# A change to a kernel

A Trainium2 kernel in raw Bass. Each change is traced through the code before it is run; then its result is given, and at the end why.

## The kernel

This version passes the check below. Parts that the changes do not touch are left out, as marked.

~~~python
from contextlib import ExitStack
import concourse.bass as bass
from concourse import mybir
F32 = mybir.dt.float32
BF16 = mybir.dt.bfloat16
I32 = mybir.dt.int32
ALU = mybir.AluOpType
ACT = mybir.ActivationFunctionType
AX = mybir.AxisListType.X
P = 128
EPS = 1e-5
NEG = -1e30
BAD_ROW = 1 << 20
class Chain:
    def __init__(self, eng, sem):
        self.eng, self.sem, self.n = eng, sem, 0
    def after(self, ins):
        ins.then_inc(self.sem, 1)
        self.n += 1
    def sync(self):
        self.eng.wait_ge(self.sem, self.n)
    def link(self, ins):
        self.after(ins)
        self.sync()
    def restart(self):
        self.sync()
        self.eng.sem_clear(self.sem)
        self.n = 0
def build(nc, d, out, sorted0, sorted1, ydram):
    B, S, C = d["L0_attn_x"].shape
    E = d["L0_ffn_router_w"].shape[0]
    F = d["L1_ffn_w1"].shape[2]
    NK = d["L0_attn_Wk"].shape[0]
    LAT = d["L1_attn_wgq"].shape[1]
    H, LH, HD, W, NL = 16, 8, 8, 32, 64
    T = S // P
    NT = B * T
    FC = F // P
    ROW = C + 2
# ... lines 40 to 42 left out
    NB = S // W
# ... lines 44 to 47 left out
    x_v = d["L0_attn_x"].rearrange("b (t p) c -> p (b t) c", p=P)
# ... lines 49 to 51 left out
    with ctx:
        def sb(name, shape, dt=F32):
            return ctx.enter_context(nc.sbuf_tensor(name, shape, dt))
        def sem(name):
# ... lines 56 to 62 stand in the diff
        mix0 = sb("mix0", [P, 2 * E * C])
        mix0_e = mix0[:, :].rearrange("p (e a c) -> p e a c", e=E, a=2)
        weT, eb_bc = mix0_e[:, :, 0, :], mix0_e[:, :, 1, :]
        pre_row = sb("pre_row", [P, ROW])[:, :]
        ident = sb("ident", [P, P])
        onesb = sb("onesb", [P, 512], BF16)
        lower = sb("lower", [P, P], BF16)
# ... lines 70 to 77 left out
        wqT = sb("wqT", [C, C])
        wkT = sb("wkT", [C, NK * C])
        wvT = sb("wvT", [C, NK, C])
        wog = sb("wog", [C, C])
# ... lines 82 to 95 stand in the diff
        wgq = sb("wgq", [C, LAT])
# ... lines 97 to 114 left out
        gate = sb("gate", [P, 2, NT])
# ... lines 116 to 126 left out
        st_all = sb("st_all", [P, NT, 6])
        mean = sb("mean", [P, NT])
        nq = sb("nq", [P, NT])
        st4 = sb("st4", [P, T, 6])
        mv4 = sb("mv4", [P, T, 2])
        rstd = sb("rstd", [P, NT])
        SPACE = 20620
        arena = sb("arena", [P, SPACE + E * F])
        w1 = arena[:, SPACE:SPACE + E * F].rearrange("p (e f) -> p e f", e=E)
        at, limit = [0], [SPACE]
        def start_views(n=0):
            at[0] = n
        def view(n, parts=P, dt=F32):
            a = arena[0:parts, at[0]:at[0] + n]
            at[0] += n
# ... lines 142 to 152 stand in the diff
        s_chain = sem("s_chain")
# ... lines 154 to 167 stand in the diff
        s_rex = sem("s_rex")
# ... lines 169 to 175 stand in the diff
            eng.sem_inc(s_alone, 1)
# ... lines 177 to 195 stand in the diff
                (raw[:, 5, :], d["L0_attn_Wo"]),
                (raw_r[:, 0, :], d["L0_ffn_router_w"]),
                (raw_r[:, 1, :], d["L1_ffn_gate_w"]),
                (raw_e, d["L0_ffn_expert_w"].rearrange("e o c -> o e c")),
                (raw_b, d["L1_ffn_b1"].rearrange("e (j f) -> (e j) f", f=P)),
# ... lines 201 to 217 stand in the diff
                (wq1[:, :], d["L1_attn_wq"]),
# ... lines 219 to 222 left out
                (wgv[:, :], d["L1_attn_wgv"]),
# ... lines 224 to 231 stand in the diff
            prefill(sorted1, s_pre[1])
        def setup_pool(g):
            ch = Chain(g, s_pool)
# ... lines 235 to 240 stand in the diff
            ch.after(g.memset(row_m[:, :], 1.0))
# ... lines 242 to 278 left out
            g.engine_nop().then_inc(s_const, 1)
        def setup_pe(pe):
# ... lines 281 to 321 stand in the diff
            v.wait_ge(s_const, 3)
            ch.link(v.tensor_reduce(head_m[:, :], block1[:, :].rearrange("p (g h) -> p h g", g=G), AX, ALU.add))
# ... lines 324 to 333 left out
            ch.restart()
        def batch(bt):
# ... lines 336 to 364 stand in the diff
                tiles = [i * 2 * T + t for t in range(2 * T)]
                if layer:
# ... lines 367 to 384 stand in the diff
                ch.link(v.tensor_tensor(rs, rs, rs, ALU.mult))
# ... lines 386 to 413 stand in the diff
            else:
                v.tensor_tensor(lg[:, :, :], src, rb_bc[:, :].unsqueeze(1).to_broadcast([P, NT, E]),
                                ALU.add).then_inc(s_lgu, 1)
# ... lines 417 to 470 stand in the diff
            ch = Chain(v, s_chain)
            nt = NT1 if layer else NT0
            v.wait_ge(s_lgu, layer + 1)
# ... lines 474 to 476 left out
            v.engine_nop().then_inc(s_rt, 1)
# ... lines 478 to 493 left out
            v.engine_nop().then_inc(s_rt, 1)
            v.wait_ge(s_rex, layer + 1)
            ch.link(v.tensor_reduce(den[:, :], ex[:, :, :], AX, ALU.add))
            ch.link(v.reciprocal(gate[:, 0, :], den[:, :]))
            if layer:
                ch.link(v.tensor_tensor(rc[:, :, :], ex[:, :, :], m2[:, :, :], ALU.mult))
# ... lines 500 to 507 stand in the diff
            while step < NT:
# ... lines 509 to 515 left out
            v.engine_nop().then_inc(s_rt, 1)
# ... lines 517 to 543 left out
        def routing_act(act, layer):
            act.wait_ge(s_rt, 3 * layer + 1)
            act.activation(ex[:, :, :], ra[:, :, :], ACT.Exp).then_inc(s_rex, 1)
# ... lines 547 to 557 stand in the diff
                                     in_=xr_all[:, t, :], in_offset=None, bounds_check=dst.shape[0] - 1,
                                     oob_is_err=False).then_inc(s_sc, 16)
# ... lines 560 to 565 left out
        a_uk = view(B * 2 * S)
# ... lines 567 to 580 stand in the diff
        a_bd = view(C)
# ... lines 582 to 598 stand in the diff
        (b_kh, b_g, b_gs, b_gt, b_gts, b_st, b_bd, b_out, b_ve, b_sq, b_rl, b_on, b_oTp, b_oTs, b_wo, b_w, b_xu) = (
            sem(n) for n in ("b_kh b_g b_gs b_gt b_gts b_st b_bd b_out b_ve b_sq b_rl b_on b_oTp b_oTs b_wo "
# ... lines 601 to 605 left out
        g_wl = [sem(f"g_wl{r}") for r in range(2)]
# ... lines 607 to 630 stand in the diff
                sp.wait_ge(g_idr, g - 1)
            sp.dma_start(g_x[g % 2], sorted0.rearrange("(n p) c -> p n c", p=P)[:, 4 * g:4 * g + 4, :]).then_inc(
                g_ld[g % 2], 16)
            if g >= 2:
                sp.wait_ge(g_yr, g)
            for j in range(4):
                e = sp.value_load(expert[0:1, 0, 4 * g + j:4 * g + j + 1], min_val=0, max_val=E - 1)
                sp.dma_start(g_w[g % 2][:, j, :, :].rearrange("p a c -> p (a c)"),
                             mix0_e[:, bass.ds(e, 1), :, :].rearrange("p o a c -> p (o a c)")).then_inc(
                    g_wl[g % 2], 16)
        def before(grp):
# ... lines 642 to 693 left out
                    bounds_check=ydram.shape[0] - 1, oob_is_err=False).then_inc(g_sc[r], 16)
# ... lines 695 to 709 stand in the diff
                pe.wait_ge(a_sqr, b + 1)
# ... lines 711 to 765 left out
        def state_pe(pe, three, two, one, grp):
# ... lines 767 to 785 left out
            if two:
# ... lines 787 to 795 stand in the diff
                group_pe_transposes(pe, grp)
# ... lines 797 to 805 stand in the diff
                pe.wait_ge(b_kh, b + 1)
                for k in range(NK):
# ... lines 808 to 898 left out
        def state_pool(g, three, two, one, grp):
            if three:
# ... lines 901 to 903 left out
                xb = x_all[:, bass.ds(b * T, T), :]
                g.tensor_tensor(xb, xb, a_w.rearrange("p (t c) -> p t c", t=T), ALU.add).then_inc(b_xu, 1)
            if before(grp):
                group_pool(g, before(grp))
# ... lines 908 to 924 stand in the diff
        f_y = [view(C) for _ in range(RING)]
# ... lines 926 to 1052 left out
        def y0_loads(sp):
            for r in range(2):
                sp.wait_ge(g_sc[r], 64 * (NGR // 2))
# ... lines 1056 to 1059 left out
        start_views()
# ... lines 1061 to 1067 stand in the diff
        c_gk = view(LH * NL).rearrange("p (h n) -> p h n", h=LH)
# ... lines 1069 to 1080 left out
        c_xp = view(2 * NL).rearrange("p (b n) -> p b n", b=2)
# ... lines 1082 to 1084 left out
        order = [n // 4 * 4 + (0, 2, 1, 3)[n % 4] for n in range(HB)]
# ... lines 1086 to 1111 left out
        c_prdy = [sem(f"c_prdy{n}") for n in range(2)]
# ... lines 1113 to 1119 stand in the diff
        def acc(name, bt):
            k = ACC.index(name) % 4
            return psum[:, k, :], c_rdy[k], c_free[k], acc_uses[name, bt[0]] + bt[1] * (2 * len(ACC) // 4)
# ... lines 1123 to 1126 left out
            return psum[:, 6 + u % 2, :], c_ordy[u % 2], c_ofree[u % 2], batch(bt) * 6 + (u // 2 + 1)
# ... lines 1128 to 1135 stand in the diff
# ... lines 1136 to 1146 left out
# ... lines 1147 to 1160 stand in the diff
            def begin(bank):
                o, rdy, free, n = bank
                pe.wait_ge(free, n)
                return o, rdy
# ... lines 1165 to 1181 stand in the diff
# ... lines 1182 to 1186 left out
                else:
                    w = dict(Q=wq1[:, :], K=wk1[:, :], gl=wgate[:, 0, :, :].rearrange("p h e -> p (h e)"),
                             gr=wgate[:, 1, :, :].rearrange("p h e -> p (h e)"))[name]
                    mm = pe.matmul(o, w, xT, start=True, stop=True)
                mm.then_inc(rdy, 1)
            def scores(u):
                o, rdy = begin(acc(f"S{u}", cur))
# ... lines 1194 to 1378 left out
        def attn1_dve(v, prev, cur, nxt):
            ch = Chain(v, s_chain)
            def bank(x):
                o, rdy, free, n = x
# ... lines 1383 to 1391 stand in the diff
                o, free = bank(pt_bank("GK", cur))
                v.tensor_tensor(c_gk[0:LAT, :, :], o[0:LAT, 0:NL].unsqueeze(1).to_broadcast([LAT, LH, NL]),
                                gk_m[:, 0:LH].unsqueeze(2).to_broadcast([LAT, LH, NL]), ALU.mult).then_inc(free, 1)
                v.wait_ge(free, pt_bank("GK", cur)[3] + 1)
                v.sem_inc(c_gkr, 1)
            def joined():
                o, free = bank(acc("remo", prev))
                v.scalar_tensor_tensor(out=c_cb, in0=c_tr, scalar=1.0, in1=o, op0=ALU.add,
                                       op1=ALU.mult).then_inc(free, 1)
                v.wait_ge(free, acc("remo", prev)[3] + 1)
                v.tensor_tensor(c_cb, c_cb, c_lg, ALU.add).then_inc(c_cbr, 1)
            def onto_stream():
                o, free = bank(acc("out", prev))
                xb = x_all[:, bass.ds(batch(prev) * T, T), :]
# ... lines 1406 to 1465 left out
            ch.restart()
# ... lines 1467 to 1473 stand in the diff
            stage(eng, (B - 1, 0), None, None)
        s_ids = sem("s_ids")
        def ids1(g):
            g.wait_ge(s_sc, 16 * NT * 2)
# ... lines 1478 to 1484 left out
# ... lines 1485 to 1491 stand in the diff
# ... lines 1492 to 1495 left out
            for b in range(B):
# ... lines 1497 to 1499 left out
                sp.dma_start(out_v[:, b * T:(b + 1) * T, :], x_all[:, b * T:(b + 1) * T, :]).then_inc(s_out, 16)
            sp.wait_ge(s_out, 16 * B)
        def last_act(act):
            with act.Fori(0, B // Z) as i:
                for r in range(Z):
                    b = i * Z + r
                    act.wait_ge(z_ld[r], (i + 1) * 32)
                    for t in range(T):
                        ins = act.activation(z_y[r][:, 0, t, :], z_y[r][:, 0, t, :], ACT.Copy,
                                             scale=gate[:, 0, bass.ds(b * T + t, 1)])
                    ins.then_inc(z_s, 1)
        def last_dve(v):
            ch = Chain(v, s_chain)
            with v.Fori(0, B // Z) as i:
                for r in range(Z):
                    b = i * Z + r
                    v.wait_ge(z_ld[r], (i + 1) * 32)
                    for t in range(T):
                        n = b * T + t
                        xt = x_all[:, bass.ds(n, 1), :].rearrange("p a c -> p (a c)")
# ... lines 1520 to 1525 left out
                    xb = x_all[:, bass.ds(b * T, T), :]
                    v.tensor_tensor(xb, xb, z_y[r][:, 0, :, :], ALU.add).then_inc(z_x, 1)
                    ch.restart()
# ... lines 1529 to 1546 stand in the diff
            last_sp(sp)
# ... lines 1548 to 1554 stand in the diff
# ... lines 1555 to 1558 left out
# ... lines 1559 to 1632 stand in the diff
# ... lines 1633 to 1636 left out
def kernel(**inputs):
# ... lines 1638 to 1647 left out
    rows = shape[0] * shape[1]
    experts = inputs["L0_ffn_router_w"].shape[0]
    out = nc.dram_tensor("out_0_dram", shape, F32, kind="ExternalOutput").ap()
    sorted0 = nc.dram_tensor("sorted0", (rows + experts * P, shape[2] + 2), F32, kind="Internal").ap()
# ... lines 1652 to 1656 left out
~~~

## The check

Each version is built for the chip and then run in the instruction-level simulator with its race detector on. The run must end, and the outputs must be finite and agree with the reference within bounds. A version can fail by a data race, a semaphore race, a deadlock, NaN or inf, wrong values, a read of memory that it has not written, or a refusal by the build. The simulator fills memory that was never written with NaN and refuses most reads of bytes that still belong to an earlier tile.

## Change 1, to the kernel above

~~~diff
--- before.py
+++ after.py
@@ -56,7 +56,7 @@
             return ctx.enter_context(nc.semaphore(name))
         x_all = sb("x_all", [P, NT, C])
         xr_all = sb("xr_all", [P, NT, ROW])
-        xnT_all = sb("xnT_all", [C, NT * P])
+        xnT_all = sb("xnT_all", [C, B * (W + S)])
         w2 = sb("w2", [P, E * FC, C])
         b1T = sb("b1T", [P, E * FC])
         b2_bc = sb("b2_bc", [P, E, C])
@@ -82,14 +82,13 @@
         woT = sb("woT", [C, C])
         rwT = sb("rwT", [C, 2, E])
         ones_row = sb("ones_row", [1, P])[:, :]
-        bo_bc = sb("bo_bc", [P, C])
         bv_bc = sb("bv_bc", [P, NK, C])
         rb_bc = sb("rb_bc", [P, E])
         lng = sb("lng", [C, 1])
         lnb = sb("lnb", [C, 1])
         bo_row = sb("bo_row", [1, C])
-        bparts = sb("bparts", [1, 3, 3 * C], BF16)
-        b3 = sb("b3", [P, 3 * C], BF16)
+        bparts = sb("bparts", [3, 3, 4 * C], BF16)
+        b3 = sb("b3", [P, 4 * C], BF16)
         wq1 = sb("wq1", [C, C])
         wk1 = sb("wk1", [C, C])
         wv1 = sb("wv1", [C, C])
@@ -142,11 +141,10 @@
             assert at[0] <= limit[0], at[0]
             return a if dt == F32 else a.bitcast(dt)
         psum = ctx.enter_context(nc.psum_tensor("psum", [P, 8, 512], F32))
-        s_x = sem("s_x")
+        s_x = [sem(f"s_x{b}") for b in range(B)]
         s_w = sem("s_w")
         s_w2 = sem("s_w2")
         s_w3 = sem("s_w3")
-        s_b3 = sem("s_b3")
         s_const = sem("s_const")
         s_pool = sem("s_pool")
         s_pre = [sem(f"s_pre{n}") for n in range(2)]
@@ -154,14 +152,15 @@
         s_achain = sem("s_achain")
         s_tr = sem("s_tr")
         s_trc = sem("s_trc")
-        s_split = sem("s_split")
+        s_bp = sem("s_bp")
+        s_setv = sem("s_setv")
+        s_seta = sem("s_seta")
         s_phase = sem("s_phase")
         s_xn = sem("s_xn")
         s_tp = sem("s_tp")
         s_xT = sem("s_xT")
         s_lgu = sem("s_lgu")
         s_lg = sem("s_lg")
-        s_cp = sem("s_cp")
         s_stat = sem("s_stat")
         s_root = sem("s_root")
         s_rt = sem("s_rt")
@@ -169,7 +168,6 @@
         s_rps = sem("s_rps")
         s_slot = sem("s_slot")
         s_sc = sem("s_sc")
-        s_bo = sem("s_bo")
         s_out = sem("s_out")
         s_alone = sem("s_alone")
         def alone(eng):
@@ -177,19 +175,24 @@
         def phase_end(eng, n):
             eng.drain().then_inc(s_phase, 1)
             eng.wait_ge(s_phase, 3 * n)
+        def xnT(b, lo=0, hi=S):
+            return xnT_all[:, b * (W + S) + W + lo:b * (W + S) + W + hi]
         start_views()
         raw = view(6 * C).rearrange("p (n c) -> p n c", n=6)
         raw_e = view(E * C).rearrange("p (n c) -> p n c", n=E)
         raw_r = view(2 * C, parts=E).rearrange("p (n c) -> p n c", n=2)
         raw_b = view(P, parts=E * FC)
-        brow = view(3 * C, parts=1)
-        bres = view(3 * C, parts=1)
+        brow = view(4 * C, parts=3)
+        bres = view(4 * C, parts=3)
         N_W = 15
         def load_list(eng, sem_, pairs):
             for dst, src in pairs:
                 eng.dma_start(dst, src).then_inc(sem_, 16)
-        def setup_loads(sp):
-            load_list(sp, s_w, [
+        def x_loads(sp):
+            for b in range(B):
+                sp.dma_start(x_all[:, b * T:(b + 1) * T, :], x_v[:, b * T:(b + 1) * T, :]).then_inc(s_x[b], 16)
+        def setup_loads(act):
+            load_list(act, s_w, [
                 (raw[:, 0, :], d["L0_attn_Wq"]),
                 (raw[:, 1:3, :], d["L0_attn_Wk"].rearrange("k o c -> o k c")),
                 (raw[:, 3:5, :], d["L0_attn_Wv"].rearrange("k o c -> o k c")),
@@ -201,17 +204,17 @@
                 (lng[:, :], d["L0_attn_ln_g"].rearrange("(c o) -> c o", o=1)),
                 (lnb[:, :], d["L0_attn_ln_b"].rearrange("(c o) -> c o", o=1)),
                 (bo_row[:, :], d["L0_attn_bo"].rearrange("(o c) -> o c", o=1)),
-                (brow[:, 0:C], d["L0_attn_bq"].rearrange("(o c) -> o c", o=1)),
-                (brow[:, C:3 * C], d["L0_attn_bk"].rearrange("(o k) c -> o (k c)", o=1)),
+                (brow[:, 0:C], d["L0_attn_bq"].partition_broadcast(3)),
+                (brow[:, C:3 * C], d["L0_attn_bk"].rearrange("k c -> (k c)").partition_broadcast(3)),
                 (bv_bc[:, :, :], d["L0_attn_bv"].partition_broadcast(P)),
                 (rb_bc[:, :], d["L0_ffn_router_b"].partition_broadcast(P))])
-            for b in range(B):
-                sp.dma_start(x_all[:, b * T:(b + 1) * T, :], x_v[:, b * T:(b + 1) * T, :]).then_inc(s_x, 16)
         N_W2 = 11
         def late_loads(sp):
             def prefill(dst, sem_):
                 v = dst.rearrange("(n p) c -> p n c", p=P)
                 sp.dma_start(v, pre_row.unsqueeze(1).to_broadcast([P, dst.shape[0] // P, ROW])).then_inc(sem_, 16)
+            sp.wait_ge(s_const, 2)
+            prefill(sorted0, s_pre[0])
             load_list(sp, s_w2, [
                 (glr[:, 0, :], d["L1_attn_gate_local_w"].rearrange("h e -> (h e)").partition_broadcast(P)),
                 (glr[:, 1, :], d["L1_attn_gate_remote_w"].rearrange("h e -> (h e)").partition_broadcast(P)),
@@ -224,8 +227,6 @@
                 (rout[:, :], d["L1_attn_r_out_w"]),
                 (wout[:, :], d["L1_attn_w_out"]),
                 (eb_bc, d["L0_ffn_expert_b"].partition_broadcast(P))])
-            sp.wait_ge(s_const, 2)
-            prefill(sorted0, s_pre[0])
             load_list(sp, s_w3, [
                 (w2[:, :, :], d["L1_ffn_w2"].rearrange("e (j f) h -> f (e j) h", f=P)),
                 (b2_bc[:, :, :], d["L1_ffn_b2"].partition_broadcast(P))])
@@ -235,6 +236,8 @@
             ch.after(g.memset(ident[:, :], 0.0))
             ch.after(g.memset(onesb[:, :], 1.0))
             ch.after(g.memset(b3[:, :], 0.0))
+            ch.after(g.memset(ones_row, 1.0))
+            ch.after(g.memset(xnT_all[:, :].rearrange("p (b n) -> p b n", b=B)[:, :, 0:W], 0.0))
             ch.after(g.memset(pre_row, 0.0))
             ch.after(g.memset(block1[:, :], 1.0))
             ch.after(g.memset(bmask[:, :, :], float(S) ** -2))
@@ -281,41 +284,64 @@
             pe.wait_ge(s_const, 2)
             pe.wait_ge(s_w, 16 * N_W)
             for i in range(4):
-                pe.transpose(psum[:, 0, i * C:(i + 1) * C], raw[:, i, :], ident[:, :])
+                pe.transpose(psum[:, 3, i * C:(i + 1) * C], raw[:, i, :], ident[:, :])
+            pe.transpose(psum[:, 7, 0:C], raw[:, 4, :], ident[:, :])
+            pe.transpose(psum[:, 4, C:2 * C], raw[:, 5, :], ident[:, :])
             for i in range(2):
-                mm = pe.transpose(psum[:, 1, i * C:(i + 1) * C], raw[:, 4 + i, :], ident[:, :])
-            for i in range(2):
-                pe.transpose(psum[:, 1, 2 * C + i * E:2 * C + (i + 1) * E], raw_r[:, i, :], ident[0:E, 0:E])
-            mm = pe.transpose(psum[:, 1, 3 * C:3 * C + E * FC], raw_b, ident[0:E * FC, 0:E * FC])
+                pe.transpose(psum[:, 4, 2 * C + i * E:2 * C + (i + 1) * E], raw_r[:, i, :], ident[0:E, 0:E])
+            mm = pe.transpose(psum[:, 4, 3 * C:3 * C + E * FC], raw_b, ident[0:E * FC, 0:E * FC])
             mm.then_inc(s_tr, 1)
             for e in range(E):
-                mm = pe.transpose(psum[:, 2 + e // 4, (e % 4) * C:(e % 4 + 1) * C], raw_e[:, e, :], ident[:, :])
+                mm = pe.transpose(psum[:, 5 + e // 4, (e % 4) * C:(e % 4 + 1) * C], raw_e[:, e, :], ident[:, :])
             mm.then_inc(s_tr, 1)
-            pe.wait_ge(s_trc, 1)
-            pe.matmul(psum[:, 4, 0:C], lnb[:, 0:1].to_broadcast([C, P]), woT[:, :], start=True, stop=False)
-            pe.wait_ge(s_split, 1)
-            pe.matmul(psum[:, 4, 0:C], ones_row, bo_row[:, :], start=False, stop=True).then_inc(s_tr, 1)
+        def setup_pe_bias(pe):
+            pe.wait_ge(s_seta, 2)
+            pe.wait_ge(s_setv, 4)
+            pe.matmul(psum[:, 7, 0:C], lnb[:, 0:1].to_broadcast([C, P]), woT[:, :], start=True, stop=False)
+            pe.matmul(psum[:, 7, 0:C], ones_row, bo_row[:, :], start=False, stop=True).then_inc(s_tr, 1)
+        def setup_act(act):
+            act.wait_ge(s_w, 16 * N_W)
+            act.wait_ge(s_tr, 1)
+            act.activation(rwT[:, :, :].rearrange("p a e -> p (a e)"), psum[:, 4, 2 * C:2 * C + 2 * E],
+                           ACT.Copy).then_inc(s_seta, 1)
+            act.activation(woT[:, :], psum[:, 4, C:2 * C], ACT.Copy).then_inc(s_seta, 1)
+            act.activation(wog[:, :], psum[:, 4, C:2 * C], ACT.Copy, scale=lng[:, 0:1]).then_inc(s_seta, 1)
+            act.activation(b1T[:, :], psum[:, 4, 3 * C:3 * C + E * FC], ACT.Copy).then_inc(s_seta, 1)
+            act.wait_ge(s_tr, 2)
+            act.activation(weT, psum[:, 5:7, :].rearrange("p a (b c) -> p (a b) c", c=C), ACT.Copy).then_inc(s_seta, 1)
+        N_SETA = 5
         def setup_dve(v):
-            ch = Chain(v, s_chain)
-            v.memset(ones_row, 1.0).then_inc(s_split, 1)
-            v.wait_ge(s_w, 16 * N_W)
             v.wait_ge(s_tr, 1)
-            ch.after(v.tensor_tensor(wqT[:, :], psum[:, 0, 0:C], ident[:, :], ALU.add))
-            ch.after(v.tensor_tensor(wkT[:, :].rearrange("p (k c) -> p k c", k=NK),
-                                     psum[:, 0, C:3 * C].rearrange("p (k c) -> p k c", k=NK),
-                                     ident[:, :].unsqueeze(1).to_broadcast([P, NK, C]), ALU.add))
-            ch.after(v.tensor_tensor(wvT[:, 0, :], psum[:, 0, 3 * C:4 * C], ident[:, :], ALU.add))
-            ch.after(v.tensor_tensor(wvT[:, 1, :], psum[:, 1, 0:C], ident[:, :], ALU.add))
-            ch.after(v.tensor_copy(rwT[:, :, :].rearrange("p a e -> p (a e)"), psum[:, 1, 2 * C:2 * C + 2 * E]))
-            ch.after(v.tensor_scalar(wog[:, :], psum[:, 1, C:2 * C], lng[:, 0:1], None, ALU.mult))
-            ch.after(v.tensor_copy(b1T[:, :], psum[:, 1, 3 * C:3 * C + E * FC]))
-            v.tensor_copy(woT[:, :], psum[:, 1, C:2 * C]).then_inc(s_trc, 1)
-            ch.sync()
-            v.wait_ge(s_tr, 2)
-            ch.after(v.tensor_copy(weT, psum[:, 2:4, :].rearrange("p a (b c) -> p (a b) c", c=C)))
+            v.tensor_tensor(wqT[:, :], psum[:, 3, 0:C], ident[:, :], ALU.add).then_inc(s_setv, 1)
+            v.tensor_tensor(wkT[:, :].rearrange("p (k c) -> p k c", k=NK),
+                            psum[:, 3, C:3 * C].rearrange("p (k c) -> p k c", k=NK),
+                            ident[:, :].unsqueeze(1).to_broadcast([P, NK, C]), ALU.add).then_inc(s_setv, 1)
+            v.tensor_tensor(wvT[:, 0, :], psum[:, 3, 3 * C:4 * C], ident[:, :], ALU.add).then_inc(s_setv, 1)
+            v.tensor_tensor(wvT[:, 1, :], psum[:, 7, 0:C], ident[:, :], ALU.add).then_inc(s_setv, 1)
+        def setup_dve_bias(v):
             v.wait_ge(s_tr, 3)
-            v.tensor_copy(bo_bc[:, :], psum[:, 4, 0:C]).then_inc(s_bo, 1)
-            ch.restart()
+            v.tensor_copy(brow[:, 3 * C:4 * C], psum[0:3, 7, 0:C]).then_inc(s_setv, 1)
+        N_SETV = 5
+        def biases_pool(g):
+            g.wait_ge(s_w, 16 * N_W)
+            g.wait_ge(s_setv, N_SETV)
+            g.tensor_copy(bparts[:, 0, :], brow).then_inc(s_bp, 1)
+            g.wait_ge(s_bp, 1)
+            g.tensor_tensor(bres, brow, bparts[:, 0, :], ALU.subtract).then_inc(s_bp, 1)
+            g.wait_ge(s_bp, 2)
+            g.tensor_copy(bparts[:, 1, :], bres).then_inc(s_bp, 1)
+            g.wait_ge(s_bp, 3)
+            g.tensor_tensor(bres, bres, bparts[:, 1, :], ALU.subtract).then_inc(s_bp, 1)
+            g.wait_ge(s_bp, 4)
+            g.tensor_copy(bparts[:, 2, :], bres).then_inc(s_bp, 1)
+            g.wait_ge(s_bp, 5)
+            for k in range(3):
+                g.tensor_scalar(bparts[:, k, :], bparts[:, k, :], ident[0:3, k:k + 1], None, ALU.mult).then_inc(s_bp, 1)
+            g.wait_ge(s_bp, 8)
+            g.tensor_tensor(bparts[:, 0, :], bparts[:, 0, :], bparts[:, 1, :], ALU.add).then_inc(s_bp, 1)
+            g.wait_ge(s_bp, 9)
+            g.tensor_tensor(b3[0:3, :], bparts[:, 0, :], bparts[:, 2, :], ALU.add).then_inc(s_bp, 1)
+        N_BP = 10
         def layer1_dve(v):
             ch = Chain(v, s_chain)
             v.wait_ge(s_w2, 16 * N_W2)
@@ -336,29 +362,19 @@
             return bt[0] + bt[1] * 2
         def two_deep(eng, stage):
             stage(eng, None, (0, 0))
-            with eng.Fori(0, B // 2 - 1) as i:
+            for i in range(B // 2 - 1):
                 stage(eng, (0, i), (1, i))
                 stage(eng, (1, i), (2, i))
             stage(eng, (B - 2, 0), (B - 1, 0))
             stage(eng, (B - 1, 0), None)
-        def biases_dve(v):
-            ch = Chain(v, s_chain)
-            ch.link(v.tensor_copy(bparts[:, 0, :], brow[:, :]))
-            ch.link(v.tensor_tensor(bres[:, :], brow[:, :], bparts[:, 0, :], ALU.subtract))
-            ch.link(v.tensor_copy(bparts[:, 1, :], bres[:, :]))
-            ch.link(v.tensor_tensor(bres[:, :], bres[:, :], bparts[:, 1, :], ALU.subtract))
-            v.tensor_copy(bparts[:, 2, :], bres[:, :]).then_inc(s_split, 1)
-            v.wait_ge(s_split, 2)
-            ch.restart()
         start_views(8200)
-        xns = [view(T * C).rearrange("p (t c) -> p t c", t=T) for _ in range(2)]
-        xns_T = [view(T * P) for _ in range(2)]
         yl = [view(T * C).rearrange("p (t c) -> p t c", t=T) for _ in range(2)]
         s_yl = [sem(f"s_yl{r}") for r in range(2)]
         s_yu = sem("s_yu")
-        s_xT2 = sem("s_xT2")
         s_rn = sem("s_rn")
         NP2 = B // 2
+        def flat(a, n):
+            return a[:, n:n + 1, :].rearrange("p a c -> p (a c)")
         def norm_dve(v, layer):
             def statistics(i):
                 ch = Chain(v, s_chain)
@@ -367,18 +383,19 @@
                     for t, n in enumerate(tiles):
                         if t % T == 0:
                             v.wait_ge(s_yl[t // T], 16 * (i + 1))
-                        xt = x_all[:, bass.ds(n, 1), :].rearrange("p a c -> p (a c)")
+                        xt = flat(x_all, n)
                         ch.after(v.scalar_tensor_tensor(out=xt, in0=yl[t // T][:, t % T, :],
-                                                        scalar=gate[:, 0, bass.ds(n, 1)], in1=xt,
+                                                        scalar=gate[:, 0, n:n + 1], in1=xt,
                                                         op0=ALU.mult, op1=ALU.add))
                     ch.sync()
                     v.sem_inc(s_yu, 2)
-                for n in tiles:
-                    xt = x_all[:, bass.ds(n, 1), :].rearrange("p a c -> p (a c)")
-                    ch.after(v.bn_stats(st_all[:, bass.ds(n, 1), :].rearrange("p a c -> p (a c)"), xt))
+                for t, n in enumerate(tiles):
+                    if not layer and t % T == 0:
+                        v.wait_ge(s_x[n // T], 16)
+                    ch.after(v.bn_stats(flat(st_all, n), flat(x_all, n)))
                 ch.sync()
-                me, qe, mo, qo = (st_all[:, bass.ds(i * 2 * T, 2 * T), k] for k in (1, 2, 4, 5))
-                m, rs, q = (a[:, bass.ds(i * 2 * T, 2 * T)] for a in (mean, rstd, nq))
+                me, qe, mo, qo = (st_all[:, i * 2 * T:(i + 1) * 2 * T, k] for k in (1, 2, 4, 5))
+                m, rs, q = (a[:, i * 2 * T:(i + 1) * 2 * T] for a in (mean, rstd, nq))
                 ch.after(v.tensor_tensor(m, me, mo, ALU.add))
                 ch.after(v.tensor_tensor(rs, me, mo, ALU.subtract))
                 ch.link(v.tensor_tensor(q, qe, qo, ALU.add))
@@ -386,28 +403,30 @@
                 ch.link(v.scalar_tensor_tensor(out=rs, in0=rs, scalar=C / 4.0, in1=q, op0=ALU.mult, op1=ALU.add))
                 v.tensor_scalar(rs, rs, 1.0 / C, EPS, ALU.mult, ALU.add).then_inc(s_stat, 1)
                 ch.restart()
-            def copies(i):
-                for r in range(2):
-                    b = i * 2 + r
-                    v.wait_ge(s_xn, B * layer + b + 1)
-                    v.tensor_copy(xr_all[:, bass.ds(b * T, T), 0:C], xns[r]).then_inc(s_cp, 1)
-            def scales(i):
+            def rows(i):
                 ch = Chain(v, s_chain)
-                m, rs = (a[:, bass.ds(i * 2 * T, 2 * T)] for a in (mean, rstd))
+                m, rs = (a[:, i * 2 * T:(i + 1) * 2 * T] for a in (mean, rstd))
                 v.wait_ge(s_root, NP2 * layer + i + 1)
                 alone(v)
                 ch.link(v.reciprocal(rs, rs))
-                v.scalar_tensor_tensor(out=m, in0=m, scalar=-0.5, in1=rs, op0=ALU.mult,
-                                       op1=ALU.mult).then_inc(s_rn, 1)
+                ch.link(v.scalar_tensor_tensor(out=m, in0=m, scalar=-0.5, in1=rs, op0=ALU.mult, op1=ALU.mult))
+                for b in (2 * i, 2 * i + 1):
+                    for t in range(T):
+                        n = b * T + t
+                        ins = v.tensor_scalar(xr_all[:, n, 0:C], flat(x_all, n), rstd[:, n:n + 1], mean[:, n:n + 1],
+                                              ALU.mult, ALU.add)
+                    ins.then_inc(s_xn, 1)
                 ch.restart()
             statistics(0)
-            scales(0)
-            with v.Fori(1, NP2) as i:
+            for i in range(1, NP2):
                 statistics(i)
-                copies(i - 1)
-                scales(i)
-            copies(NP2 - 1)
-            v.wait_ge(s_lg, B * (layer + 1) + 2)
+                rows(i - 1)
+                if i == 2 and not layer:
+                    setup_dve(v)
+            rows(NP2 - 1)
+            if not layer:
+                setup_dve_bias(v)
+            v.wait_ge(s_lg, B * (layer + 1))
             src = psum[:, 2, 0:NT * E].rearrange("p (t e) -> p t e", t=NT)
             if layer:
                 v.tensor_copy(lg[:, :, :], src).then_inc(s_lgu, 1)
@@ -417,54 +436,39 @@
         def norm_pe(pe, layer):
             def stage(pe, prev, cur):
                 if cur:
-                    r = cur[0] % 2
-                    k = batch(cur) + B * layer
+                    b = batch(cur)
+                    k = b + B * layer
                     pe.wait_ge(s_xn, k + 1)
-                    pe.wait_ge(s_xT2, k + 1)
+                    if k >= 2:
+                        pe.wait_ge(s_xT, k - 1)
                     for t in range(T):
-                        mm = pe.transpose(psum[:, r, t * P:(t + 1) * P], xns[r][:, t, :], ident[:, :])
+                        mm = pe.transpose(psum[:, b % 2, t * P:(t + 1) * P], xr_all[:, b * T + t, 0:C], ident[:, :])
                     mm.then_inc(s_tp, 1)
                 if prev:
-                    r = prev[0] % 2
                     b = batch(prev)
                     pe.wait_ge(s_xT, b + (B * layer + 1))
                     for t in range(T):
-                        mm = pe.matmul(psum[:, 2, bass.ds(b * (T * E) + t * E, E)],
-                                       xns_T[r][:, t * P:(t + 1) * P], rwT[:, layer, :], start=True, stop=True)
+                        mm = pe.matmul(psum[:, 2, b * (T * E) + t * E:b * (T * E) + (t + 1) * E],
+                                       xnT(b, t * P, (t + 1) * P), rwT[:, layer, :], start=True, stop=True)
                     mm.then_inc(s_lg, 1)
             two_deep(pe, stage)
         def norm_act(act, layer):
-            def roots(i):
-                rs = rstd[:, bass.ds(i * 2 * T, 2 * T)]
+            def root(i):
+                rs = rstd[:, i * 2 * T:(i + 1) * 2 * T]
                 act.wait_ge(s_stat, i + (NP2 * layer + 1))
                 act.activation(rs, rs, ACT.Sqrt).then_inc(s_root, 1)
-            def rows(i):
-                act.wait_ge(s_rn, i + (NP2 * layer + 1))
-                for r in range(2):
-                    b = i * 2 + r
-                    k = b + B * layer
-                    act.wait_ge(s_tp, k + 1)
-                    act.wait_ge(s_cp, k + 1)
-                    for t in range(T):
-                        n = bass.ds(b * T + t, 1)
-                        ins = act.activation(xns[r][:, t, :], x_all[:, n, :].rearrange("p a c -> p (a c)"),
-                                             ACT.Identity, bias=mean[:, n], scale=rstd[:, n])
-                    ins.then_inc(s_xn, 1)
             def channels(i):
-                for r in range(2):
-                    b = i * 2 + r
-                    k = b + B * layer
-                    act.wait_ge(s_tp, k + 3)
-                    act.wait_ge(s_lg, k + 1)
-                    act.activation(xns_T[r], psum[:, r, :], ACT.Copy).then_inc(s_xT, 1)
-                    act.activation(xnT_all[:, bass.ds(b * S, S)], psum[:, r, :], ACT.Copy).then_inc(s_xT2, 1)
-            roots(0)
-            with act.Fori(0, NP2 - 1) as i:
-                rows(i)
-                roots(i + 1)
+                for b in (2 * i, 2 * i + 1):
+                    act.wait_ge(s_tp, B * layer + b + 1)
+                    act.activation(xnT(b), psum[:, b % 2, :], ACT.Copy).then_inc(s_xT, 1)
+            root(0)
+            root(1)
+            if not layer:
+                setup_act(act)
+            for i in range(NP2):
+                if i + 2 < NP2:
+                    root(i + 2)
                 channels(i)
-            rows(NP2 - 1)
-            channels(NP2 - 1)
         def bc_e(a):
             return a.unsqueeze(2).to_broadcast([P, NT, E])
         def routing_dve(v, layer):
@@ -500,8 +504,8 @@
                 ch.link(v.tensor_reduce(tie[:, :], rc[:, :, :], AX, ALU.add))
                 ch.link(v.tensor_tensor(gate[:, 1, :], tie[:, :], gate[:, 0, :], ALU.mult))
             v.wait_ge(s_rps, layer + 1)
-            tot = psum[:, 5, 0:NT * E].rearrange("p (t e) -> p t e", t=NT)
-            before = psum[:, 4, 0:NT * E].rearrange("p (t e) -> p t e", t=NT)
+            tot = psum[:, 7, 0:NT * E].rearrange("p (t e) -> p t e", t=NT)
+            before = psum[:, 6, 0:NT * E].rearrange("p (t e) -> p t e", t=NT)
             ch.link(v.tensor_copy(ra[:, :, :], tot))
             src, dst = ra, rc
             step = 1
@@ -547,11 +551,11 @@
         def routing_pe(pe, layer):
             pe.wait_ge(s_rt, 3 * layer + 2)
             m = mb[:, :, :].rearrange("p t e -> p (t e)")
-            pe.matmul(psum[:, 4, 0:NT * E], lower[:, :], m, start=True, stop=True)
-            pe.matmul(psum[:, 5, 0:NT * E], onesb[:, 0:P], m, start=True, stop=True).then_inc(s_rps, 1)
+            pe.matmul(psum[:, 6, 0:NT * E], lower[:, :], m, start=True, stop=True)
+            pe.matmul(psum[:, 7, 0:NT * E], onesb[:, 0:P], m, start=True, stop=True).then_inc(s_rps, 1)
         def scatter_pool(g, layer, choice, dst):
             g.wait_ge(s_slot, layer + 1)
-            g.wait_ge(s_cp, B * (layer + 1) + 2)
+            g.wait_ge(s_xn, B * (layer + 1))
             g.wait_ge(s_pre[layer], 16)
             for t in range(NT):
                 g.indirect_dma_start(out=dst, out_offset=bass.IndirectOffsetOnAxis(ap=slot[:, choice, t:t + 1], axis=0),
@@ -567,14 +571,13 @@
         a_zqs = view(B * S)
         a_nn = view(B * NN)
         both = at[0]
-        a_xT = [view(S) for _ in range(2)]
         a_uq = [view(S) for _ in range(2)]
         a_tk = [view(2 * S) for _ in range(2)]
         a_sq = [view(S) for _ in range(2)]
         a_k2 = view(2 * S)
+        assert at[0] - both <= 6600
         start_views(both)
         a_kh = [view(2 * S).rearrange("p (t k c) -> p t k c", t=T, k=NK) for _ in range(2)]
-        a_zq = [view(S) for _ in range(2)]
         a_G = view(2 * NG).rearrange("p (k c) -> p k c", k=NK)
         a_GT = view(2 * C).rearrange("p (k c) -> p k c", k=NK)
         a_s = view(2 * C).rearrange("p (k c) -> p k c", k=NK)
@@ -582,17 +585,17 @@
         a_on = view(S).rearrange("p (t c) -> p t c", t=T)
         a_oT = view(S)
         a_w = view(S)
-        g_x = [view(4 * ROW).rearrange("p (j c) -> p j c", j=4) for _ in range(2)]
         g_y = view(4 * C).rearrange("p (j c) -> p j c", j=4)
         g_xT = view(4 * P)
+        a_o = [view(S).rearrange("p (t c) -> p t c", t=T) for _ in range(2)]
+        assert at[0] - both <= 6600
+        start_views(both + 6600)
+        g_x = [view(4 * ROW).rearrange("p (j c) -> p j c", j=4) for _ in range(2)]
         g_w = [view(8 * C).rearrange("p (j a c) -> p j a c", j=4, a=2) for _ in range(2)]
-        a_o = [view(S).rearrange("p (t c) -> p t c", t=T) for _ in range(2)]
         limit[0] = SPACE
         small = [cmp_[:, k:k + n] for k, n in ((0, NKN), (NKN, NQN), (NKN + NQN, NQN), (NKN + 2 * NQN, T),
                                                (NKN + 2 * NQN + T, T), (NKN + 2 * NQN + 2 * T, T))]
         a_kn, a_rq, a_ve, a_rl, a_nb = small[0], small[1:3], small[3], small[4], small[5]
-        a_ld = [sem(f"a_ld{r}") for r in range(2)]
-        b_ld = [sem(f"b_ld{r}") for r in range(2)]
         (a_q, a_tqr, a_uqr, a_zqr, a_sqr, a_nsq, a_nsu, a_k, a_tkr, a_ukr, a_k2r, a_red, a_root, b_all) = (
             sem(n) for n in ("a_q a_tqr a_uqr a_zqr a_sqr a_nsq a_nsu a_k a_tkr a_ukr a_k2r a_red a_root "
                              "b_all").split())
@@ -607,24 +610,12 @@
         g_sc = [sem(f"g_sc{r}") for r in range(2)]
         NGR = NT0 // 4
         assert NGR == B + 2
-        def attn0_loads(sp):
-            sp.wait_ge(s_phase, 6)
-            for b in range(B):
-                if b >= 2:
-                    sp.wait_ge(a_k, b - 1)
-                sp.dma_start(a_xT[b % 2], xnT_all[:, b * S:(b + 1) * S]).then_inc(a_ld[b % 2], 16)
-            sp.wait_ge(b_all, 1)
-            for b in range(B):
-                if b >= 2:
-                    sp.wait_ge(b_out, b - 1)
-                sp.dma_start(a_zq[b % 2], a_zqs[:, b * S:(b + 1) * S]).then_inc(b_ld[b % 2], 16)
-                if b == 0:
-                    sp.wait_ge(s_sc, 16 * NT)
-                    group_load(sp, 0)
-                    group_load(sp, 1)
-                else:
-                    group_load(sp, b + 1)
-            group_load(sp, B + 1)
+        def group_loads(sp):
+            sp.wait_ge(s_w2, 16 * N_W2)
+            sp.wait_ge(s_seta, N_SETA)
+            sp.wait_ge(s_sc, 16 * NT)
+            for grp in range(NGR):
+                group_load(sp, grp)
         def group_load(sp, g):
             if g >= 2:
                 sp.wait_ge(g_xTp, g - 1)
@@ -695,15 +686,14 @@
         def feat_pe(pe, prev, cur):
             if cur:
                 b, r = batch(cur), cur[0] % 2
-                pe.wait_ge(a_ld[r], (cur[1] + (cur[0] // 2 + 1)) * 16)
                 pe.wait_ge(a_uqr, b + 1)
                 pe.matmul(psum[:, r, :], b3[:, 0:C], onesb[:, :], start=True, stop=False)
-                pe.matmul(psum[:, r, :], wqT[:, :], a_xT[r], start=False, stop=True).then_inc(a_q, 1)
+                pe.matmul(psum[:, r, :], wqT[:, :], xnT(b), start=False, stop=True).then_inc(a_q, 1)
                 pe.wait_ge(a_ukr, b + 1)
                 for t in range(T):
                     o = psum[:, 2 + 2 * r + t // 2, (t % 2) * 2 * C:(t % 2 + 1) * 2 * C]
                     pe.matmul(o, onesb[:, 0:P], b3[:, C:3 * C], start=True, stop=False)
-                    mm = pe.matmul(o, a_xT[r][:, t * P:(t + 1) * P], wkT[:, :], start=False, stop=True)
+                    mm = pe.matmul(o, xnT(b, t * P, (t + 1) * P), wkT[:, :], start=False, stop=True)
                 mm.then_inc(a_k, 1)
             if prev:
                 b, r = batch(prev), prev[0] % 2
@@ -787,9 +777,8 @@
                 b, r = batch(two), two[0] % 2
                 pe.wait_ge(b_bd, b + 1)
                 alone(pe)
-                pe.wait_ge(b_ld[r], (two[1] + (two[0] // 2 + 1)) * 16)
                 for t in range(T):
-                    mm = pe.matmul(psum[:, 4, t * C:(t + 1) * C], a_zq[r][:, t * P:(t + 1) * P],
+                    mm = pe.matmul(psum[:, 4, t * C:(t + 1) * C], a_zqs[:, b * S + t * P:b * S + (t + 1) * P],
                                    a_bd, start=True, stop=True)
                 mm.then_inc(b_out, 1)
             if three:
@@ -797,9 +786,11 @@
                 b = batch(three)
                 pe.wait_ge(b_oTs, b + 1)
                 pe.wait_ge(b_w, b + 1)
+                pe.matmul(psum[:, 7, :], onesb[:, 0:P], b3[:, 3 * C:4 * C].unsqueeze(1).to_broadcast([P, T, C]),
+                          start=True, stop=False, skip_group_check=True)
                 for t in range(T):
                     mm = pe.matmul(psum[:, 7, t * C:(t + 1) * C], a_oT[:, t * P:(t + 1) * P], wog[:, :],
-                                   start=True, stop=True)
+                                   start=False, stop=(t == T - 1), skip_group_check=True)
                 mm.then_inc(b_wo, 1)
             if one:
                 b, r = batch(one), one[0] % 2
@@ -908,17 +899,11 @@
         def states(eng, stage):
             stage(eng, None, None, (0, 0), (0, 0))
             stage(eng, None, (0, 0), (1, 0), (1, 0))
-            with eng.Fori(0, B // 2 - 1) as i:
+            for i in range(B // 2 - 1):
                 stage(eng, (0, i), (1, i), (2, i), (2, i))
                 stage(eng, (1, i), (2, i), (3, i), (3, i))
             stage(eng, (B - 2, 0), (B - 1, 0), None, (B, 0))
             stage(eng, (B - 1, 0), None, None, (B + 1, 0))
-        def bias_pool(g):
-            g.wait_ge(s_bo, 1)
-            g.wait_ge(s_phase, 6)
-            with g.Fori(0, B) as b:
-                xb = x_all[:, bass.ds(b * T, T), :]
-                g.tensor_tensor(xb, xb, bo_bc[:, :].unsqueeze(1).to_broadcast([P, T, C]), ALU.add).then_inc(s_bo, 1)
         start_views()
         RING = 8
         f_x = [view(ROW) for _ in range(RING)]
@@ -1061,7 +1046,6 @@
         W2 = 2 * W
         XP = W + S
         NP_ = NB // 2
-        c_xT = [view(XP) for _ in range(2)]
         c_kz = view(G * XP).rearrange("p (g n) -> p g n", g=G)
         c_q = mix0[:, 0:NB * P].rearrange("p (n h q) -> p n h q", n=NB, h=G)
         c_gq = view(S)
@@ -1113,7 +1097,6 @@
         c_pfree = [sem(f"c_pfree{n}") for n in range(2)]
         c_ordy = [sem(f"c_ordy{n}") for n in range(2)]
         c_ofree = [sem(f"c_ofree{n}") for n in range(2)]
-        c_ld = [sem(f"c_ld{n}") for n in range(2)]
         (c_init, c_xpr, c_qr, c_gqr, c_gkr, c_tr_, c_sxr, c_pr, c_pTr, c_zr, c_remr, c_rTr, c_cbr) = (
             sem(n) for n in ("c_init c_xpr c_qr c_gqr c_gkr c_tanh c_sxr c_pr c_pTr c_zr c_remr c_rTr "
                              "c_cbr").split())
@@ -1128,8 +1111,8 @@
         def attn1_init(g):
             ch = Chain(g, s_pool)
             g.sem_clear(s_pool)
-            g.wait_ge(s_phase, 12)
-            for a in (c_xT[0], c_xT[1], c_kz[:, 0, :], c_kz[:, 1, :], c_kz[:, 2, :], c_kz[:, 3, :]):
+            g.wait_ge(s_phase, 6)
+            for a in (c_kz[:, 0, :], c_kz[:, 1, :], c_kz[:, 2, :], c_kz[:, 3, :]):
                 ch.link(g.memset(a[:, 0:W], 0.0))
             step = S // NL
             ch.link(g.memset(c_gq[LAT:P, :], 1.0))
@@ -1147,14 +1130,6 @@
             ch.link(g.memset(c_gv[0:64, :, 0, HD:HD + 1], 1.0))
             ch.link(g.memset(c_gv[64:P, :, 1, HD:HD + 1], 1.0))
             g.engine_nop().then_inc(c_init, 1)
-        def attn1_loads(sp):
-            sp.wait_ge(c_init, 1)
-            for b in range(B):
-                if b >= 2:
-                    _, rdy, _, n = acc("gr", (b - 2, 0))
-                    sp.wait_ge(rdy, n)
-                    sp.wait_ge(c_xpr, b - 1)
-                sp.dma_start(c_xT[b % 2][:, W:XP], xnT_all[:, b * S:(b + 1) * S]).then_inc(c_ld[b % 2], 16)
         def unit_at(s, lag, prev, cur):
             return (s - lag, cur) if s >= lag else (U + s - lag, prev)
         def attn1_pe(pe, prev, cur, nxt):
@@ -1165,17 +1140,15 @@
             def project(name, bt):
                 if not bt:
                     return
-                r = bt[0] % 2
-                xT = c_xT[r][:, W:XP]
-                if name == "Q":
-                    pe.wait_ge(c_ld[r], (bt[1] + (bt[0] // 2 + 1)) * 16)
+                b = batch(bt)
+                xT = xnT(b)
                 if name in ("GV", "GK"):
                     pe.wait_ge(c_xpr, batch(bt) + 1)
                 o, rdy = begin(pt_bank(name, bt) if name == "GK" else acc(name, bt))
                 if name[0] == "V":
                     for j in range(NP_ // 2):
                         first = W * (int(name[1]) * HB + order[2 * j])
-                        mm = pe.matmul(o[:, j * C:(j + 1) * C], c_xT[r][:, first:first + 2 * W2], wv1[:, :],
+                        mm = pe.matmul(o[:, j * C:(j + 1) * C], xnT(b, first - W, first - W + 2 * W2), wv1[:, :],
                                        start=True, stop=True)
                 elif name == "GV":
                     mm = pe.matmul(o[:, 0:LAT], c_xp.rearrange("p b n -> p (b n)"), wgv[:, :], start=True,
@@ -1383,9 +1356,7 @@
                 v.wait_ge(rdy, n)
                 return o, free
             def pooled():
-                r = cur[0] % 2
-                v.wait_ge(c_ld[r], (cur[1] + (cur[0] // 2 + 1)) * 16)
-                ch.link(v.tensor_reduce(c_xp[:, 0, :], c_xT[r][:, W:XP].rearrange("p (n e) -> p n e", n=NL), AX,
+                ch.link(v.tensor_reduce(c_xp[:, 0, :], xnT(batch(cur)).rearrange("p (n e) -> p n e", n=NL), AX,
                                         ALU.add))
                 v.tensor_copy(c_xp[:, 1, :], c_xp[:, 0, :]).then_inc(c_xpr, 1)
             def latent_keys():
@@ -1467,7 +1438,7 @@
         def attn1(eng, stage):
             stage(eng, None, None, (0, 0))
             stage(eng, None, (0, 0), (1, 0))
-            with eng.Fori(0, B // 2 - 1) as i:
+            for i in range(B // 2 - 1):
                 stage(eng, (0, i), (1, i), (2, i))
                 stage(eng, (1, i), (2, i), (3, i))
             stage(eng, (B - 2, 0), (B - 1, 0), None)
@@ -1485,7 +1456,7 @@
         z_s = sem("z_s")
         z_x = sem("z_x")
         def last_sp(sp):
-            sp.wait_ge(s_phase, 15)
+            sp.wait_ge(s_phase, 9)
             for r in range(RING):
                 sp.wait_ge(f_sc[r], 16 * ((NT1U - r - 1) // RING + 1))
             def load(b):
@@ -1529,18 +1500,14 @@
         block = ctx.enter_context(nc.Block())
         @block.sync
         def _(sp):
-            setup_loads(sp)
+            x_loads(sp)
             late_loads(sp)
-            sp.wait_ge(s_split, 2)
-            for k in range(3):
-                sp.dma_start(b3[k:k + 1, :], bparts[:, k, :]).then_inc(s_b3, 16)
-            attn0_loads(sp)
-            sp.wait_ge(s_phase, 9)
+            group_loads(sp)
+            sp.wait_ge(s_phase, 3)
             sp.wait_ge(b_xu, 1 + B)
             y0_loads(sp)
             sp.dma_start(w1, d["L1_ffn_w1"].rearrange("e h f -> h e f")).then_inc(s_w3, 16)
-            attn1_loads(sp)
-            sp.wait_ge(s_phase, 15)
+            sp.wait_ge(s_phase, 9)
             sp.wait_ge(s_sc, 16 * NT * 3)
             sp.wait_ge(s_w3, 48)
             ffn_sp(sp)
@@ -1548,7 +1515,7 @@
         @block.gpsimd
         def _(g):
             setup_pool(g)
-            bias_pool(g)
+            biases_pool(g)
             scatter_pool(g, 0, 0, sorted0)
             states(g, state_pool)
             group_pool(g, (B + 1, 0))
@@ -1559,74 +1526,69 @@
             ffn_pool(g)
         @block.scalar
         def _(act):
-            phase_end(act, 1)
+            setup_loads(act)
             norm_act(act, 0)
-            phase_end(act, 2)
             routing_act(act, 0)
             two_deep(act, feat_act)
             roots_act(act)
             states(act, state_act)
-            phase_end(act, 3)
+            phase_end(act, 1)
             norm_act(act, 1)
-            phase_end(act, 4)
+            phase_end(act, 2)
             routing_act(act, 1)
             act.wait_ge(c_init, 1)
             attn1(act, attn1_act)
-            phase_end(act, 5)
+            phase_end(act, 3)
             ffn_act(act)
             last_act(act)
         @block.vector
         def _(v):
-            for s, n in [(s_tp, 2), (s_lg, 2), (s_xT2, 2), (s_cp, 2), (a_uqr, 2), (a_zqr, 2), (a_ukr, 2),
+            for s, n in [(a_uqr, 2), (a_zqr, 2), (a_ukr, 2),
                          (a_nsu, 2), (a_nsq, 1), (a_red, 1), (b_w, 1), (b_xu, 1), (g_yr, 1)] + [
                     (q, 1) for q in c_free + c_pfree + c_ofree]:
                 v.sem_inc(s, n)
-            setup_dve(v)
-            phase_end(v, 1)
-            v.wait_ge(s_x, 16 * B)
             norm_dve(v, 0)
-            phase_end(v, 2)
-            biases_dve(v)
             routing_dve(v, 0)
+            two_deep(v, feat_dve)
             layer1_dve(v)
-            v.wait_ge(s_bo, 1 + B)
-            two_deep(v, feat_dve)
             roots_dve(v)
             states(v, state_dve)
             group_results(v, (B + 1, 0))
-            phase_end(v, 3)
+            phase_end(v, 1)
             v.wait_ge(s_sc, 16 * NT)
             v.wait_ge(b_xu, 1 + B)
             norm_dve(v, 1)
-            phase_end(v, 4)
+            phase_end(v, 2)
             routing_dve(v, 1)
             v.wait_ge(c_init, 1)
             attn1(v, attn1_dve)
-            phase_end(v, 5)
+            phase_end(v, 3)
             v.wait_ge(s_w3, 48)
             ffn_dve(v)
             last_dve(v)
         @block.tensor
         def _(pe):
             setup_pe(pe)
-            phase_end(pe, 1)
+            pe.wait_ge(s_seta, 1)
             norm_pe(pe, 0)
-            phase_end(pe, 2)
+            setup_pe_bias(pe)
             pe.wait_ge(s_const, 3)
+            pe.wait_ge(s_seta, N_SETA)
+            pe.wait_ge(s_setv, N_SETV)
             routing_pe(pe, 0)
-            pe.wait_ge(s_b3, 48)
-            pe.wait_ge(s_rt, 3)
+            pe.wait_ge(s_bp, N_BP)
+            pe.wait_ge(s_lgu, 1)
             two_deep(pe, feat_pe)
             pe.wait_ge(s_w2, 16 * N_W2)
             states(pe, state_pe)
             group_pe_products(pe, (B + 1, 0))
-            phase_end(pe, 3)
+            phase_end(pe, 1)
             norm_pe(pe, 1)
-            phase_end(pe, 4)
+            phase_end(pe, 2)
             routing_pe(pe, 1)
             pe.wait_ge(c_init, 1)
             attn1(pe, attn1_pe)
-            phase_end(pe, 5)
+            phase_end(pe, 3)
             pe.wait_ge(s_w3, 48)
             ffn_pe(pe)
 _INS = ["L0_attn_x", "L0_attn_Wq", "L0_attn_bq", "L0_attn_Wk", "L0_attn_bk", "L0_attn_Wv", "L0_attn_bv",
~~~

### Trace

1. The hunks, in order.
- xnT_all becomes [C, B*(W+S)]; bo_bc goes; bparts and b3 widen to 4C columns.
- s_x becomes a list; s_bp, s_setv and s_seta arrive; s_b3, s_split, s_cp and s_bo go. xnT(b) is defined; brow and bres have 3 partitions.
- x loads go on SP, weight loads on ACT; the sorted0 prefill moves earlier; Pool memsets ones_row and the W-wide pads.
- Setup transposes move to PSUM banks 3 to 7, with evacuation split over ACT and DVE. The bo bias goes to brow column 3C, and Pool splits it.
- norm: DVE writes normalized rows straight into xr_all, PE transposes from there, ACT writes xnT. Loops are unrolled.
- Routing PSUM moves from 4/5 to 6/7.
- The attn0 scratch is laid out again, without a_xT and a_zq; group loads run apart; bias_pool goes; the bo bias enters through bank 7.
- attn1 loses c_xT. Phases fall from five to three.

2. Sizes. Transposing raw tiles against ident gives C=128; matmuls into a whole 512-column bank with xnT(b) give S=512, T=4. Banks 5:7 holding E transposes of 128 columns give E=8. B is not printed. Does `if i == 2 and not layer: setup_dve(v)` ever run? It needs NP2 = B//2 of at least 3. `start_views(8200)` sits just above a_uk = B*1024 = 8192 at B=8, which suggests B=8 and NP2=4. With B=4 setup_dve would be skipped and s_setv would never reach 4. B=8 is inferred, not printed.

3. SBUF growth per partition at B=8: xnT 17408 against 16384 (+1024), b3 +256, bparts +768, bo_bc -512; net +1536 bytes. The total cannot be formed from the printed lines. Arena: a_uq, a_tk, a_sq, a_k2 = 1024+2048+1024+1024 = 5120, below 6600. The second set is 2048+2NG+256+256+128+1536+512+512+1024 = 6272+2NG, below 6600 for NG up to 164; NG is not printed. Then g_x 1040 and g_w 2048 follow. `limit[0] = SPACE` afterwards implies that an unseen line raises the limit first; that line is left out.

4. Does layer-0 norm deadlock? DVE: statistics 0, 1, rows 0, statistics 2, rows 1, setup_dve, statistics 3, rows 2, rows 3, bias. ACT: root 0, root 1, setup_act, root 2, channels 0, root 3, channels 1, and so on. root 1 needs s_stat 2, which DVE gives before rows(0). setup_act needs s_tr 2, which PE gives after s_w and s_const 2 only. rows(2) needs s_root 3, given before channels(0). PE's `pe.wait_ge(s_seta, 1)` is met in setup_act. No cycle in this stretch.

5. Transpose banks 0/1. Batch 2 (k=2) waits s_xT ≥ 1, the copy of batch 0 from bank 0. Batch 7 waits s_xT ≥ 6, the copy of batch 5. In layer 1, k=8 waits s_xT ≥ 7, batch 6 of the old layer. Each is exactly the previous reader of that bank. ACT waits s_tp k+1 before reading. The dropped seeds of s_tp and s_lg match the new counts: s_lg reaches B per layer and DVE waits B*(layer+1).

6. Setup banks. s_tr 1 follows writes to 3, 7 and 4; DVE then reads 3 and 7, ACT reads 4, while PE writes 5 and 6. ACT reads 5:7 after s_tr 2. Bank 7 is rewritten by setup_pe_bias after `pe.wait_ge(s_setv, 4)`, its reader's increment, with s_seta 2 covering woT. routing_pe writes 6 and 7 after s_seta 5 and s_setv 5, the last readers. The Trainium skill's rule that engines must not meet in one PSUM bank and quadrant is kept here.

7. setup_dve lost `v.wait_ge(s_w, ...)`. Are rb_bc, bv_bc and ident ready? DVE waits s_tr 1, and PE raised it after s_w 240 and s_const 2. The ACT list still has 15 DMAs, so N_W agrees.

8. The bias split. Pool waits s_w and s_setv 5, so all four quarters of brow are written. Counts on s_bp: 1, 2, 3, 4, 5, then three masks to 8, one add to 9, the last to 10. Every dependent step has its wait. Row k keeps only part k after multiplying by ident[0:3,k], so the two adds join with zeros and bf16 loses nothing. b3 rows 3 to 127 stay zero from the memset. PE waits `s_bp, N_BP`. Pool reads SBUF only; the PSUM read is DVE's.
The arena under brow and bres (2176 to 3200) is later a_uk; the features depend on a_q, which PE issues after that wait.

9. Bank 7 in state_pe: one start matmul covers all 512 columns with b3[:,3C:4C] repeated four times, then four with start=False add. The skill says a write without first_mm adds where the bit is set, and the first matmul set all 512 columns. The sum is bo + lnb·Wo per row, formerly added by bias_pool, so the removed x_all pass is replaced. The 3-D moving operand with a 2-D output has 512 elements on both sides; any further shape check is unseen.

10. Routing now overlaps features: PE waits s_lgu 1, not s_rt 3, before feat_pe. Bank 2 is free by s_lgu. feat writes 0, 1 and 2 to 5; DVE reads 6 and 7 in routing. Could feat's `prev` half touch 6 or 7 early? It begins with `pe.wait_ge(a_sqr, b + 1)`; its banks are left out. feat_dve follows routing_dve on DVE, so if the squares pass through DVE they come later. Not shown in full, but no printed line conflicts.

11. xr_all: scatter waits s_xn B*(layer+1), after every row. Layer 1 rows follow `v.wait_ge(s_sc, 16 * NT)`, so the DMA reads have landed. Only the last of four tensor_scalars increments; DVE is a strict FIFO by the skill.

12. a_zqs read directly: PE waits b_bd, made after the roots; the writer is left out, but a_sqr waits follow each batch. xnT(b) was fully written before feat since norm_pe waited every s_xT. Group loads: g_x and g_w lie at both+6600, clear of all feature scratch, so b_all is not needed for them; weT comes by s_seta 5, eb_bc by s_w2, sorted0 by s_sc. g_y and g_xT now fall on a_k2; their writes come in the states, behind the roots, whose lines are unseen.

13. attn1: V0 with order 0 reads xnT(b, -32, 96), the pad zeroed by Pool; the largest first is 32*13 = 416, read up to 544 = W+S. No column strays into the next batch. yl at 8200 is loaded after s_phase 3, when a_zqs is dead. Phase numbers: SP waits 3 and 9, init 6; all match phase_end 1, 3 and 2.

14. Weighing: nothing printed fails. The riskiest new access is PE and DVE sharing time between routing banks 6/7 and the features, closed on the printed part by feat writing banks 0 to 5 and by the a_sqr wait. What remains are B, the unseen feat banks and the SBUF total. The forecast is a pass.

Verdict before the run: it passes the check (chance of passing: 75 in 100).

### Result

The version passed the check. It also gave the right result on a Trainium2 chip.

## Why change 1 passed

A near version failed with a data race:

~~~text
RaceCondition: Single-core race (core 0)
READ(mix0) without proper synchronization with prior op WRITE(mix0) that updates s_w2 to 176, but this READ only waited on s_w2 >= 0. Both are SDMA packets (numbered per (queue, engine) ring, over the whole run, in the order their producers registered them): prior is packets on HWDGE queue of SP (qSPDynamicHW) engines 0,1,2,3,4,5,6,7,8,9,10,11,12,13,14,15 (#19 on engine 0); current is packets on HWDGE queue of SP (qSPDynamicHW) engines 0,1,2,3,4,5,6,7,8,9,10,11,12,13,14,15 (#24 on engine 0): same ring (engine 0), but no packet from #19 up to (not including) #24 carries DMB, and a bit on the la [cut]
[cut]
~~~

From that version to this one:

~~~diff
--- before.py
+++ after.py
@@ -612,4 +612,6 @@
         assert NGR == B + 2
         def group_loads(sp):
+            sp.wait_ge(s_w2, 16 * N_W2)
+            sp.wait_ge(s_seta, N_SETA)
             sp.wait_ge(s_sc, 16 * NT)
             for grp in range(NGR):
~~~

The change frees the expert-group loads from `sp.wait_ge(s_phase, 6)` and `sp.wait_ge(b_all, 1)`. `group_load` copies slices of `mix0_e` by DMA. Its `weT` half is written by ACT and its `eb_bc` half by a DMA in `late_loads`, on the same SP queue.

The easiest break is `eb_bc`. `sp.wait_ge(s_sc, 16 * NT)` follows routing and scatter, and no printed link on that path waits for `s_w2`. The near version's message says so: a READ of `mix0` against the WRITE that brings `s_w2` to 176 (11 loads of 16), having waited only for `s_w2 >= 0`, both on SP's HWDGE queue. The likely pair is the `eb_bc` load and a `g_w` load; the message does not name the lines.

The deciding rule is the Trainium skill's page on DMA: one queue does not order two DMAs, and only the full semaphore count says that the data landed. `sp.wait_ge(s_w2, 16 * N_W2)` supplies it. The `weT` wait is a second guard, since PE already waits for `N_SETA` before `routing_pe`.

In the earlier kernel `layer1_dve` waited for `s_w2` before the features, and SP waited for `b_all` before group 0. That chain was the likely protection; the incrementer of `b_all` is left out.

The trace in hindsight. The forecast was right. Step 12 decided it: it closed `mix0_e` with "weT comes by s_seta 5, eb_bc by s_w2" and `sorted0` by `s_sc`, the three sources of a group load. Step 14 ranked the routing banks as the riskiest place, while the near run shows the `eb_bc` read to be a real one.

One reason in step 5 is false: for layer 1, batch 6's copy is not the previous reader of bank 0, because `feat_pe` writes banks 0 and 1 between the two layers. There the drains of `phase_end` 1, which PE waits for before `norm_pe(pe, 1)`, are the guard, so the conclusion stands. Step 2 inferred B=8. Steps 3, 10 and 12 rested on left-out lines (NG, the raised limit, the later feature banks, the roots). The pass settles these for the simulator: the space fits and no race arises there. The chip run gave the right result.

To carry over. When DMA reads are moved out from behind a phase wait, list every writer of the source buffer and find a wait that covers each; the shared queue alone does not order such a read behind an earlier DMA's write.
